# A change to a kernel

A Trainium2 kernel in raw Bass. Each change is traced through the code before it is run; then its result is given, and at the end why.

## The inputs

From the reference program:

~~~python
kernel_name = 'mk_xattn_ffn_d4_seqx_r8_8e31cc'
~~~

The reference program's inputs, by name, type and shape:

~~~text
x: float32 [32, 128, 128]
ctx_2048: float32 [32, 128, 256]
itok_Bx1_68_817: int32 [32, 1]
mask_BxS2_if0: int32 [32, 128]
mask_BxS2_ik0: int32 [32, 128]
mask_BxS2_fk1: float32 [32, 128]
L0_xattn_b: float32 [128]
L0_ffn_w1: float32 [8, 128, 512]
L0_ffn_w2: float32 [8, 512, 128]
L1_xattn_W_in: float32 [128, 128]
L1_xattn_b_in: float32 [128]
L1_xattn_g_res: float32 [128]
L1_xattn_g_init: float32 [256]
L1_ffn_attention_mask: float32 [4, 1, 512, 512]
L1_ffn_position_ids: int32 [4, 512]
L1_ffn_router_w: float32 [128, 1]
L1_ffn_router_b: float32 [1]
L1_ffn_wq: float32 [128, 128]
L1_ffn_wk: float32 [128, 128]
L1_ffn_wv: float32 [128, 128]
L1_ffn_wo: float32 [128, 128]
L1_ffn_w1: float32 [128, 512]
L1_ffn_w2: float32 [512, 128]
L1_ffn_ln1: float32 [128]
L1_ffn_ln2: float32 [128]
L2_xattn_b: float32 [1]
L2_ffn_w1: float32 [512, 128]
L2_ffn_conv_w: float32 [512, 1, 3]
L2_ffn_conv_b: float32 [512]
L2_ffn_w2: float32 [128, 512]
L3_xattn_W_src: float32 [256, 256]
L3_xattn_b_src: float32 [256]
L3_xattn_W_tgt: float32 [128, 128]
L3_xattn_b_tgt: float32 [128]
L3_xattn_W_out: float32 [128, 256]
L3_xattn_b_out: float32 [128]
L3_ffn_norm1_w: float32 [128]
L3_ffn_norm2_w: float32 [128]
L3_ffn_Wq: float32 [128, 128]
L3_ffn_Wdkv: float32 [64, 128]
L3_ffn_Wuk: float32 [128, 64]
L3_ffn_Wuv: float32 [128, 64]
L3_ffn_Wo: float32 [128, 128]
L3_ffn_ln_g: float32 [64]
L3_ffn_ln_b: float32 [64]
L3_ffn_gate_w: float32 [4, 128]
L3_ffn_gate_b: float32 [4]
L3_ffn_W1: float32 [4, 512, 128]
L3_ffn_b1: float32 [4, 512]
L3_ffn_W2: float32 [4, 128, 512]
L3_ffn_b2: float32 [4, 128]
~~~

## The kernel

This version passes the check below. Parts that the changes do not touch are left out, as marked.

~~~python
import itertools
from contextlib import ExitStack
import numpy as np
import concourse.bass as bass
from concourse import mybir
F32 = mybir.dt.float32
BF16 = mybir.dt.bfloat16
I32 = mybir.dt.int32
ALU = mybir.AluOpType
ACT = mybir.ActivationFunctionType
AX = mybir.AxisListType
B, S, D = 32, 128, 128
# ... lines 13 to 58 left out
def in_turns(*chains):
    going = list(chains)
    waits = {}
    while going:
        for chain in list(going):
# ... lines 64 to 69 left out
            elif link is not None:
# ... lines 71 to 82 left out
BIASES = ("L0", "L2", "L3")
def build(nc, t_in, out):
    with ExitStack() as ctx_:
# ... lines 86 to 91 left out
        def after(name, n=0):
# ... lines 93 to 119 left out
        sel_bias = sb("sel_bias", [128, 128], BF16)
        sel_rows = sb("sel_rows", [128, 5])
        shift_all = sb("shift_all", [128, B])
        bias_col = sb("bias_col", [128, 3, B])
        probs = sb("probs", [128, 2, 16 * 128])
        v_wide = sb("v_wide", [128, 2, COL_TILES * 82])
        pv_pick = sb("pv_pick", [128, 2, 72])
        pv = sb("pv", [128, 2, 256])
        row32 = sb("row32", [128, 2, 128])
        neg_max = sb("neg_max", [128, RING, 16])
        nm3 = sb("nm3", [128, RING, 128], BF16)
        nmT = sb("nmT", [128, RING, 128], BF16)
        inv_den = sb("inv_den", [128, 2, 16])
        o_sb = sb("o_sb", [128, 2, 128])
        oT = sb("oT", [128, 2, 128])
        stat = sb("stat", [128, TILES, 6])
        stats_all = sb("stats_all", [128, B, 6])
        mean_all = sb("mean_all", [128, B])
        inv_all = sb("inv_all", [128, 2 * B])
        moment = sb("moment", [128, 6, 2 * B])
        table_junk = sb("table_junk", [128, 24])
        mv = sb("mv", [128, 2, 8])
        bank_b = [ps[:, i, :].bitcast(BF16) for i in range(8)]
        def v_blocks(slot, heads):
            n = 41 if heads == 16 else 32
            return v_wide[:, slot, 0:heads * n].rearrange("p (h n) -> p h n", h=heads)
        def v_tile(slot, heads, tile, i):
            at = tile * 82 + 32 * i if heads == 16 else tile * 32
            return v_wide[:, slot, at:at + 32]
        moments_taken = {}
        def moments_vector(dve, kind, stats=None, n=B, beside=None):
            c = moments_taken["v"] = moments_taken.get("v", 0) + 1
            st = stats_all[:] if stats is None else stats
            q = Seq(dve, sem("vector_step"), moments_taken)
            w = n if beside is None else 2 * n
            mean, inv = mean_all[:, 0:n], inv_all[:, 0:w]
            part, var, root, twice, apart, square = (moment[:, i, 0:n] for i in range(6))
            wide_part, wide_var, wide_root = (moment[:, i, 0:w] for i in range(3))
            other = moment[:, 1, n:2 * n]
            V = nc.vector
            times, plus = {"ln": (1.0, 1e-5), "ln_rms": (1.0 + 1e-5, 1e-10),
                           "ln_rms6": (1.0 + 1e-6, 1e-11), "rms": (1.0, 1e-6)}[kind]
            q.count(V.tensor_tensor(apart, st[:, :, 1], st[:, :, 4], ALU.subtract))
            q.count(V.tensor_tensor(part, st[:, :, 2], st[:, :, 5], ALU.add))
            if beside == "ctx":
                q.count(V.tensor_scalar(other, ctx_sq[:], 1.0 / C, 1e-5, ALU.mult, ALU.add))
            q(V.tensor_tensor(twice, st[:, :, 1], st[:, :, 4], ALU.add))
            q.count(V.scalar_tensor_tensor(apart, apart, 0.25 * times, apart, ALU.mult, ALU.mult))
            q.count(V.tensor_scalar(part, part, times / D, plus, ALU.mult, ALU.add))
            if kind == "rms":
                q(V.scalar_tensor_tensor(square, twice, 0.25, twice, ALU.mult, ALU.mult))
                q(V.tensor_tensor(part, part, square, ALU.add))
            else:
                q(V.tensor_scalar(mean, twice, 0.5, None, ALU.mult))
            q(V.tensor_tensor(var, part, apart, ALU.add))
            if beside == "ln":
                q(V.tensor_scalar(other, var, 1.0 / (1.0 + 1e-6), 1e-5 - 1e-11, ALU.mult, ALU.add))
            dve.sem_inc(sem("variance"), 1)
            dve.wait_ge(sem("deviation"), c)
            q(V.reciprocal(inv, wide_root))
            q(V.scalar_tensor_tensor(wide_part, inv, -0.5, inv, ALU.mult, ALU.mult))
            q(V.tensor_tensor(wide_part, wide_part, wide_var, ALU.mult))
            q(V.scalar_tensor_tensor(inv, wide_part, 1.5, inv, ALU.add, ALU.mult))
        def table_for(act, function):
            act.wait_ge(sem("ones_set"), 1)
            at = moments_taken["table"] = moments_taken.get("table", -1) + 1
            nc.scalar.activation(table_junk[:, at:at + 1], ones[:, 0:1], function)
        def moments_scalar(act, n=B):
            c = moments_taken["s"] = moments_taken.get("s", 0) + 1
            table_for(act, ACT.Sqrt)
            act.wait_ge(sem("variance"), c)
            nc.scalar.activation(moment[:, 2, 0:n], moment[:, 1, 0:n], ACT.Sqrt).then_inc(sem("deviation"), 1)
        def norm(dst, b, k=None):
            return nc.vector.tensor_scalar(dst, x_all[:, b, :], mean_all[:, bass.ts(b, 1)], inv_all[:, bass.ts(b, 1)],
                                           ALU.subtract, ALU.mult)
        def measure(dve, updated, b, rows=x_all):
            dve.wait_ge(updated[0], updated[1] + b + 1)
            nc.vector.bn_stats(stats_all[:, b, :], rows[:, b, :]).then_inc(sem("measured"), 1)
        def parts_of(heads):
            dh = D // heads
# ... lines 200 to 206 stand in the diff
            return "first_turned" if L in LOW else "last_turned"
        def product_at(L):
            return ps[:, 7, 0:128] if L in LOW else ps[:, 6, 384:512]
        BANKS = {'L0': 'ring', 'L1': 'pairs', 'L2': 'items', 'L3': 'items', 'L4': 'pairs'}
        def raw_jobs(L):
            return {"ring": 4, "pairs": 2, "banks": 2, "items": 1}[BANKS[L]]
        def final_jobs(L):
            return {"ring": 4, "pairs": 2, "banks": 4, "items": 1}[BANKS[L]]
        def raw_pair(b):
            return (2 * b + 1) % 3
        def final_pair(b):
            return 2 * b % 3
        def raw_at(L, b, g, heads_width):
            if BANKS[L] == "items":
                return 2 * raw_pair(b) + g // 2, heads_width * (g % 2)
            return raw_bank(L, b, g), 0
        def final_at(L, b, g, heads_width):
            if BANKS[L] == "items":
                return 2 * final_pair(b) + g // 2, heads_width * (g % 2)
            return final_bank(L, b, g), 0
        def raw_bank(L, b, g):
            return (4 * b + g) % 3 if BANKS[L] == "ring" else 4 * (g // 2) + g % 2
        def final_bank(L, b, g):
            return 3 + (4 * b + (g + 2) % 4) % 3 if BANKS[L] == "ring" else 2 + g % 2
        def attention_counts(L, count, heads, post):
            once = ([] if post else ["q_row"]) + ["nm_split", "v_ready", "q_masked", "kT_ready", "nmT_ready", "weighted", "pv_ready",
                    "o_scaled", "x_updated", "nm_link", "o_link"]
            once += ["oT_ready"] if post else []
            once += ["bias_set"] if L in BIASES else []
            counts = {n: count for n in once}
            counts.update({"max_taken": raw_jobs(L) * count, "raw_scores": max(raw_jobs(L), 2) * count})
            counts.update({"scores": max(final_jobs(L), 2) * count, "probs_ready": final_jobs(L) * count})
            if L == "L4":
                counts["probs_masked"] = 2 * count
            counts.update({n: count + TURN_LAG[post] - 1 for n in ("first_turned", "last_turned")})
            if L in BIASES:
                counts["early_nmT"] = 2
            return counts
        def done(engine, name, item, count, each=1):
            if isinstance(item, int):
                if item < 0:
                    return
                item = min(item, count - 1)
            engine.wait_ge(*after(name, (item + 1) * each))
        def attention_vector(dve, L, count, heads, normalise, post):
            dh, per, N = parts_of(heads)
            H2 = heads // 2
            mask_at = 0 if heads == 16 else 4
            heads_mask = hmask[:, mask_at:mask_at + per].unsqueeze(2).broadcast_to([128, per, 128])
            if normalise:
                nc.vector.scalar_tensor_tensor(shift_all[:], mean_all[:], -1.0, inv_all[:, 0:B], ALU.mult,
                                               ALU.mult).then_inc(sem("shift_ready"), 1)
            def take_max(b, k, u):
                if raw_jobs(L) == 1:
                    if u:
                        dve.wait_ge(*after("raw_scores", b * 2 + 2))
                        done(dve, "nm_split", b - RING, count)
                        pair = 2 * raw_pair(b)
                        nc.vector.tensor_reduce(neg_max[:, k, 0:heads].rearrange("p (a h) -> p a h", a=2),
                                                ps[:, pair:pair + 2, 0:2 * N].rearrange("p a (h k) -> p a h k", h=2 * per),
                                                AX.X, ALU.max, negate=True).then_inc(sem("max_taken"), 1)
                    return
                done(dve, "nm_split", b - RING, count)
                if raw_jobs(L) == 4:
                    for g in (2 * u, 2 * u + 1):
                        dve.wait_ge(*after("raw_scores", b * 4 + g + 1))
                        nc.vector.tensor_reduce(neg_max[:, k, per * g:per * g + per],
                                                ps[:, raw_bank(L, b, g), 0:N].rearrange("p (h k) -> p h k", h=per),
                                                AX.X, ALU.max, negate=True).then_inc(sem("max_taken"), 1)
                    return
                dve.wait_ge(*after("raw_scores", b * 2 + (u + 1)))
                nc.vector.tensor_reduce(neg_max[:, k, H2 * u:H2 * u + H2].rearrange("p (a h) -> p a h", a=2),
                                        ps[:, 4 * u:4 * u + 2, 0:N].rearrange("p a (h k) -> p a h k", h=per),
                                        AX.X, ALU.max, negate=True).then_inc(sem("max_taken"), 1)
# ... lines 281 to 287 stand in the diff
                done(dve, "scores", b - RING, count, max(final_jobs(L), 2))
                nc.vector.tensor_tensor(qTm[:, k, 0:N].rearrange("p (i q) -> p i q", i=per),
                                        ps[:, 6, 0:128].unsqueeze(1).broadcast_to([128, per, 128]),
                                        heads_mask, ALU.mult).then_inc(sem("q_masked"), 1)
            def take_kT(b, k):
                dve.wait_ge(*after("first_turned", b + 1))
                if normalise:
                    nc.vector.tensor_scalar(kT[:, k, :], ps[:, 6, 128:256],
                                            k_scale[:, 0 if L == "L0" else 1, bass.ts(b, 1)], None,
                                            ALU.mult).then_inc(sem("kT_ready"), 1)
                elif L == "L1":
                    nc.vector.tensor_scalar(kT[:, k, :], ps[:, 6, 128:256], 8 ** -0.5, None,
                                            ALU.mult).then_inc(sem("kT_ready"), 1)
                else:
                    nc.vector.tensor_copy(kT[:, k, :], ps[:, 6, 128:256]).then_inc(sem("kT_ready"), 1)
            def take_oT(b, k):
                dve.wait_ge(*after("first_turned", b + 7))
                if L in LOW:
                    done(dve, "nmT_ready", b + 7 - 3, count)
                nc.vector.tensor_copy(oT[:, k % 2, :], ps[:, 6, 256:384]).then_inc(sem("oT_ready"), 1)
            def take_o(b, k):
                got = ps[:, 7, 256:256 + heads * (dh + 1)].rearrange("p (h d) -> p h d", h=heads)
                o = o_sb[:, k % 2, :].rearrange("p (h d) -> p h d", h=heads)
                link = Link(dve, after("o_link"), b, 1)
                dve.wait_ge(*after("last_turned", b + 6))
                if L not in LOW:
                    done(dve, "nmT_ready", b + 3, count)
                link(nc.vector.reciprocal(inv_den[:, k % 2, 0:heads], got[:, :, dh]))
                link.end()
                if post:
                    done(dve, "first_turned", b + (7 - 2 - 1), count + TURN_LAG[True] - 1)
                else:
                    done(dve, "x_updated", b - 2, count)
                nc.vector.tensor_tensor(o, got[:, :, 0:dh], inv_den[:, k % 2, 0:heads].unsqueeze(2).broadcast_to(
                    [128, heads, dh]), ALU.mult).then_inc(sem("o_scaled"), 1)
            def add_post(b, k):
                dve.wait_ge(*after("last_turned" if L in LOW else "first_turned", b + 8))
                stream = {"L1": x1_tiles, "L3": x_all, "L4": z_all}[L]
                dst = stream[:, b, :]
                nc.vector.tensor_tensor(dst, dst, product_at(L), ALU.add).then_inc(sem("x_updated"), 1)
                if count == B:
                    measure(dve, after("x_updated"), b, stream)
                else:
                    dve.wait_ge(*after("x_updated", b + 1))
                    nc.vector.bn_stats(stat[:, b, :], x1_tiles[:, b, :]).then_inc(sem("tile_measured"), 1)
            batches = iter(range(B))
            def pass_on():
                for b in itertools.islice(batches, 3):
                    nc.vector.scalar_tensor_tensor(x_all[:, b, :], q_all[:, b, :], keep[:, b:b + 1], x_all[:, b, :],
                                                   ALU.mult, ALU.add).then_inc(sem("ga_passed"), 1)
            def step(items):
                def at(lag, stage, *more):
                    if lag in items:
                        stage(*items[lag], *more)
                at(2, take_max, 0)
                if L in LOW:
                    at(6, take_o)
                    if post:
                        at(8, add_post)
                at(1, take_qT)
                at(1, take_kT)
                if post:
                    at(7, take_oT)
                if L not in LOW:
                    at(6, take_o)
                if L not in LOW:
                    at(8, add_post)
                at(2, take_max, 1)
                if L == "L1":
                    pass_on()
                if not post:
                    at(7, lambda b, k: measure(dve, after("x_updated"), b))
            whole_steps(dve, count, 8 if post else 7, step)
        def attention_gpsimd(pool, L, count, heads, raw):
            dh, per, N = parts_of(heads)
            post = not raw
            def copy_rows(b, k):
                if L == "L0":
                    context_loaded(pool, b)
                    if b == 28:
                        split_biases(pool)
                if L in BIASES:
                    done(pool, max_turned(L), b - 4, count)
                    spots = nm3[:, (k + 2) % RING, :].rearrange("p (g c) -> p g c", g=4)[:, :, 8:11]
                    nc.gpsimd.tensor_copy(spots, bias3[:, BIASES.index(L), b, :].unsqueeze(1).broadcast_to(
# ... lines 373 to 399 left out
            if L == "L4":
# ... lines 401 to 404 left out
            if L == "L4":
                work += [(4, lambda b, k: cut(b, k, 1))]
            steps(pool, count, work)
        def attention_scalar(act, L, count, heads, raw, post):
            dh, per, N = parts_of(heads)
            def norm_q(b, k):
                if isinstance(b, int) and b == 0:
                    act.wait_ge(sem("shift_ready"), 1 if L == "L0" else 2)
# ... lines 413 to 415 left out
            def take_nmT(b, k):
                act.wait_ge(*after(max_turned(L), b + 3))
                done(act, "scores", b - RING, count, max(final_jobs(L), 2))
                if L in BIASES:
# ... lines 420 to 424 left out
            def exps(b, k, u):
                done(act, "weighted", b - 2, count)
                bias = bias_col[:, BIASES.index(L), bass.ts(b, 1)] if L in BIASES else 0.0
# ... lines 428 to 453 left out
            def step(items):
# ... lines 455 to 458 left out
                if L in BIASES and 1 in items and isinstance(items[1][0], int) and items[1][0] < 2:
# ... lines 460 to 466 left out
                if L == "L0":
# ... lines 468 to 470 left out
        def attention_tensor(pe, L, count, heads, mask_parts, mask, post_w):
# ... lines 472 to 478 left out
            cut_later = L == "L4"
            four = [128, per, 128]
            def raw_free(b, g):
# ... lines 482 to 484 left out
                elif b and g % 2 == 0:
                    pe.wait_ge(*after("max_taken", (b - 1) * 2 + g // 2 + 1))
            def final_free(b, g):
# ... lines 488 to 491 left out
                elif g == 0:
                    pe.wait_ge(*after("probs_ready", b * 2 + 1))
                elif g == 2:
# ... lines 495 to 497 left out
            def halves(r_item, s_item, u):
# ... lines 499 to 502 left out
                if s_item is not None:
# ... lines 504 to 509 left out
                    for g in s_groups:
                        if whole and g == 0:
                            done(pe, "max_taken", b + 1, count)
                        elif not whole:
# ... lines 514 to 525 left out
                if r_item is not None:
                    b, k = r_item
                    if u == 0:
                        done(pe, "q_masked", b, count)
                        done(pe, "kT_ready", b, count)
                        if L in BIASES:
# ... lines 532 to 537 left out
                    elif whole:
# ... lines 539 to 541 left out
                    if L in BIASES:
# ... lines 543 to 594 left out
            def turns(items):
# ... lines 596 to 599 left out
                def max_read():
                    done(pe, "nmT_ready", at_one - 3, count)
                    if L in BIASES and at_one in (1, 2):
                        pe.wait_ge(*after("early_nmT", at_one))
                early = L in BIASES and at_one < 2
                def turn_max(last):
                    if not (item(3) or early):
                        return last
                    if L in BIASES and item(1):
# ... lines 609 to 619 left out
                def first_part():
# ... lines 621 to 624 left out
                    if L in LOW:
                        max_read()
                    elif post:
                        done(pe, "x_updated", at_one - 8, count)
                    last = None
                    if post and L not in LOW:
# ... lines 631 to 635 left out
                    if item(1):
                        b, k = item(1)
                        if L == "L0":
# ... lines 639 to 643 left out
                    if L in LOW:
# ... lines 645 to 649 left out
                def last_part():
                    if L not in LOW:
                        max_read()
                    elif post:
# ... lines 654 to 656 left out
                    last = turn_max(None) if L not in LOW else product() if post else None
# ... lines 658 to 667 left out
                if L not in LOW:
# ... lines 669 to 673 left out
            def weighted(b, k):
                done(pe, "v_ready", b, count)
                done(pe, "pv_ready", b - 1, count)
                if L not in LOW:
                    done(pe, "nmT_ready", b + 2, count)
                elif post:
# ... lines 680 to 682 left out
                for half in (1, 0):
# ... lines 684 to 686 left out
                    elif half:
# ... lines 688 to 696 left out
            def step(items):
# ... lines 698 to 710 left out
                if L == "L0" and min(items) >= 3:
# ... lines 712 to 812 left out
        def sum_products(pe, part):
            if part == 0:
                pe.wait_ge(sem("l0_weights"), 32)
                pe.wait_ge(*after("max_taken", raw_jobs("L0") * B))
# ... lines 817 to 1452 left out
        def expert_vector(dve):
# ... lines 1454 to 1501 left out
            def group(i, k):
                if is_first(i):
                    for _ in prepare(0, 0):
                        pass
# ... lines 1506 to 1542 left out
        def expert_tensor(pe):
# ... lines 1544 to 1579 left out
            def group(i, k):
                if is_first(i):
                    for _ in prepare(0, 0):
                        pass
# ... lines 1584 to 1586 left out
                for c in range(CHUNKS):
# ... lines 1588 to 1595 left out
                    elif not is_last(i):
# ... lines 1597 to 1791 left out
        phases = [
            dict(sync=prep_sync, scalar=prep_scalar, gpsimd=prep_gpsimd, vector=prep_vector),
            dict(vector=lambda e: attention_vector(e, "L0", B, 16, True, False),
                 counts=attention_counts("L0", B, 16, False),
                 gpsimd=lambda e: attention_gpsimd(e, "L0", B, 16, True),
                 scalar=lambda e: attention_scalar(e, "L0", B, 16, True, False),
                 tensor=lambda e: attention_tensor(e, "L0", B, 16, 0, None, None), sync=late_loads),
# ... lines 1799 to 1810 left out
            dict(vector=lambda e: attention_vector(e, "L2", B, 8, True, False),
                 counts=attention_counts("L2", B, 8, False),
                 gpsimd=lambda e: attention_gpsimd(e, "L2", B, 8, True),
                 scalar=lambda e: attention_scalar(e, "L2", B, 8, True, False),
                 tensor=lambda e: attention_tensor(e, "L2", B, 8, 0, None, None)),
# ... lines 1816 to 1819 left out
            dict(vector=lambda e: attention_vector(e, "L3", B, 8, False, True),
                 counts=attention_counts("L3", B, 8, True),
                 gpsimd=lambda e: attention_gpsimd(e, "L3", B, 8, False),
                 scalar=lambda e: attention_scalar(e, "L3", B, 8, False, True),
                 tensor=lambda e: attention_tensor(e, "L3", B, 8, 0, None, w_out2[:])),
# ... lines 1825 to 1827 left out
            dict(vector=lambda e: attention_vector(e, "L4", B, 16, False, True),
                 counts=attention_counts("L4", B, 16, True),
                 gpsimd=lambda e: attention_gpsimd(e, "L4", B, 16, False),
                 scalar=lambda e: attention_scalar(e, "L4", B, 16, False, True),
                 tensor=lambda e: attention_tensor(e, "L4", B, 16, 1, causal_mask, w_o3[:]),
# ... lines 1833 to 1947 left out
~~~

## The check

Each version is built for the chip and then run in the instruction-level simulator with its race detector on. The run must end, and the outputs must be finite and agree with the reference within bounds. A version can fail by a data race, a semaphore race, a deadlock, NaN or inf, wrong values, a read of memory that it has not written, or a refusal by the build. The simulator fills memory that was never written with NaN and refuses most reads of bytes that still belong to an earlier tile.

## Change 1, to the kernel above

~~~diff
--- before.py
+++ after.py
@@ -200,7 +200,7 @@
             per = 32 // dh
             return dh, per, per * 128
         TURN_LAG = {True: 8, False: 6}
-        LOW = ("L0", "L2") + ("L3",)
+        LOW = ("L0", "L2") + ("L3", "L4")
         def turned_max(L):
             return bank_b[7][:, 800:928] if L not in LOW else bank_b[6][:, 512:640] if L in ("L0", "L2") else bank_b[6][:, 768:896]
         def max_turned(L):
@@ -281,7 +281,9 @@
             def take_qT(b, k):
                 dve.wait_ge(*after("first_turned", b + 1))
                 if L in LOW:
-                    if b < 2:
+                    if b < 2 and L not in BIASES:
+                        pass
+                    elif b < 2:
                         dve.wait_ge(*after("early_nmT", b + 1))
                     else:
                         done(dve, "nmT_ready", b - 2, count)
~~~

### Trace

1. The hunks.
   - Hunk 1 puts "L4" in `LOW`. For L4 this moves `turned_max` from bank 7 to `bank_b[6][:, 768:896]`, `max_turned` to "first_turned" and `product_at` to `ps[:, 7, 0:128]`. It also flips every `L in LOW` branch.
   - Hunk 2 changes `take_qT`: for b < 2 in a LOW layer outside `BIASES`, no "early_nmT" wait is made.

2. Columns of bank 6. The bf16 range 768:896 is fp32 columns 384:448. The other L4 tenants are q at 0:128, k at 128:256 and oT at 256:384. The maximum ends at 448, below 512. Nothing overlaps, and the old product at 384:512 has left for bank 7.

3. Columns of bank 7. L4 has 16 heads with dh = 8, so `got` covers 256 to 256 + 16*9 = 400. The product takes 0:128. The output columns of `weighted` are in lines left out. In LOW that function takes the `elif post:` branch, whose body is also left out. It is keyed on `post`, so L4 enters the same branch as L3.

4. Does dropping the early wait leave a bank-6 conflict between ScalarE and VectorE? The Trainium skill's PSUM page says that two engines on one bank and quadrant collide, reads against reads included.
   - `take_nmT` for item b waits for `after(max_turned(L), b + 3)`, so item 0 waits for first_turned 3.
   - `take_qT` for b = 0 and b = 1 waits for first_turned 1 and 2. L4 is not in `BIASES`, so `early` is false and `turn_max` returns unless `item(3)` exists. At those trips no L4 maximum has been turned.
   - The count "early_nmT" exists only under `if L in BIASES`, so L4 has no such increments. Waiting for it would have been wrong; the `pass` matches.

5. Trip b = 2. `take_qT` waits for first_turned 3, then nmT_ready for item 0, count 1. ScalarE makes that read after first_turned 3, so the VectorE read follows it. `take_kT` comes next on VectorE, behind that wait. Middle trip b = 15 uses nmT item 13 and last trip b = 31 uses item 29: the same distance.

6. `take_oT` at lag 7. It waits for first_turned b + 7 and `done(dve, "nmT_ready", b + 7 - 3, count)`. For b = 0 the item is 4, which is `item(3)` of that step (at_one = 6, since lag 1 has 6 and lag 3 has 4). For b = 28 the item would be 32 and `done` caps it at 31. No impossible count results.

7. Can TensorE overwrite bank 6 while ScalarE reads the maximum? `first_part` in LOW calls `max_read()`, waiting for nmT_ready of at_one - 3, the item turned in the preceding step (its lag 3 is at_one - 1 - 2). The early clause is skipped for L4, rightly, because nothing was turned early.

8. VectorE order in `step` becomes take_max 0, take_o, add_post, take_qT, take_kT, take_oT, take_max 1. Is there a cycle?
   - `take_o` for b waits for last_turned b + 6, the step where at_one = b + 5. Its `post` wait is first_turned b + 5, one step earlier.
   - `add_post` waits for last_turned b + 8, matching `product() if post` in `last_part`. That product needs oT, taken at lag 7 one step earlier.
   - `last_part` must therefore run without this step's q_masked. L0 places real maxima ahead of `take_o`, and L3 has the post branch; L4 combines both. The TensorE and ScalarE step bodies are left out, and no printed line closes a cycle.

9. Pairs layout. Raw banks are 0, 1, 4, 5 and final banks 2, 3, so scores avoid banks 6 and 7. In `halves`, the L4 raw wait on max_taken concerns the previous item, already taken by VectorE in earlier steps.

10. Does `take_o`, without its nmT_ready wait, meet ScalarE in bank 7? The old wait guarded the maximum in that bank, which has left. Other bank-7 readers are ordered by lines left out. add_post and take_o share the VectorE queue.

11. Counts. `attention_counts` does not test LOW; first_turned and last_turned each have 32 + 7 = 39. The last waits, add_post at 31 + 8 = 39 and take_oT at 31 + 7 = 38, are reachable. The Pool's use of `max_turned` in `copy_rows` is guarded by `BIASES`.

12. Weighing. The riskiest new access is VectorE reading q in bank 6 beside ScalarE's maximum; `done(dve, "nmT_ready", b - 2, count)` closes it from b = 2, and no maximum exists before. The residual risk is a hang or bank conflict in unseen L4 lines. The forecast is a pass.

Verdict before the run: it passes the check (chance of passing: 69 in 100).

### Result

The version passed the check. It also gave the right result on a Trainium2 chip.

## Why change 1 passed

A near version deadlocked:

~~~text
DeadlockException: Deadlock detected!
simulate(): machine quiescent with 21 timeline(s) still parked — deadlock:
  core 0 I-10091: parked on SemWait { wait: SyncWait { sync_type: semaphore, id: 123, ant_name: Some("early_nmT"), wait_mode: sem_ge_imm, wait_value: Some(7), wait_reg: None }, receive_overhead_ns: 7 }
  core 0 I-151: parked on SemWait { wait: SyncWait { sync_type: semaphore, id: 108, ant_name: Some("phase_done"), wait_mode: sem_ge_imm, wait_value: Some(70), wait_reg: None }, receive_overhead_ns: 0 }
[cut]
~~~

From that version to this one:

~~~diff
--- before.py
+++ after.py
@@ -282,5 +282,7 @@
                 dve.wait_ge(*after("first_turned", b + 1))
                 if L in LOW:
-                    if b < 2:
+                    if b < 2 and L not in BIASES:
+                        pass
+                    elif b < 2:
                         dve.wait_ge(*after("early_nmT", b + 1))
                     else:
~~~

The place most easily broken was `take_qT` for the first two items. Putting "L4" in `LOW` sends it into the branch that waited for "early_nmT" when b < 2. That semaphore has a count only under `if L in BIASES`, 2 per layer, and L4 is not in `BIASES`.

The near version lacks `if b < 2 and L not in BIASES: pass`, and its message names "early_nmT" with wait value 7. L0, L2 and L3 contribute 3 × 2 = 6, so 7 fits L4's first wait, 6 + 1. The message prints no source line, but the two versions differ only in whether this wait is made, and the version without it passed. The rule is from the code: a wait for more than the earlier phases have added needs an increment in its own layer.

Skipping is sound against an L4 maximum. `take_nmT` for item 0 waits for `after(max_turned(L), b + 3)`, first_turned 3. `turn_max` turns nothing without `item(3)` when `early` is false. From b = 2, `done(dve, "nmT_ready", b - 2, count)` puts the VectorE read of bank 6 after ScalarE's. That the read for b = 1 ends before ScalarE reads item 0 rests on TensorE lines left out. The chip run also gave the right result.

The trace in hindsight. The forecast was right. Step 4 decided it: L4 has no "early_nmT" increments, so the `pass` matches. Its account covers reads for b = 0 and 1 before any maximum exists, but not whether the b = 1 read has finished when ScalarE reads item 0; TensorE's waits there are left out. Step 9's "already taken by VectorE in earlier steps" rests on the left-out raw step order. Steps 3, 8 and 10 also lean on left-out lines and say so. The pass settles for the simulator the doubt of step 8, a cycle in the new VectorE order. The chip run shows only a right result.

To carry over. When a layer is added to a set that selects branches, check for each wait in the newly entered branch whether that layer produces the increments, and, where the wait is skipped, what else orders the accesses it guarded.
